# Tensor-engine waits guarding the shared PSUM auxiliary bank across the attention heads and at the end of attention

A Trainium2 kernel in raw Bass, reviewed for correctness before it was run.

## The reference

~~~python
import numpy as np
import jax
import jax.numpy as jnp
def _softmax(x, axis=-1):
    return jax.nn.softmax(x, axis=axis)
def _gelu(x):
    return jax.nn.gelu(x, approximate=True)
def _silu(x):
    return jax.nn.silu(x)
def _sigmoid(x):
    return jax.nn.sigmoid(x)
def _layernorm(x, axis=-1, eps=1e-05):
    m = jnp.mean(x, axis=axis, keepdims=True)
    v = jnp.var(x, axis=axis, keepdims=True)
    return (x - m) / jnp.sqrt(v + eps)
def _scatter_add(tgt, idx, src, axis=0):
    return tgt.at[idx].add(src)
def _segment_sum(src, seg, n):
    return jax.ops.segment_sum(src, seg, n)
kernel_name = 'mk_adaln_d1_jaxref_r8_554dfc'
def setup_inputs(seed: int=0):
    np.random.seed(seed)
    _w = jnp.asarray
    def _L0_attn_setup():
        import jax, jax.numpy as jnp
        import numpy as np
        B, S, D = (2, 256, 128)
        H = 16
        HD = D // H
        def _rope_tables(seq_len, head_dim, dtype):
            pos = jnp.arange(seq_len, dtype=dtype)
            inv = jnp.power(10000.0, -2.0 * jnp.arange(head_dim // 2, dtype=dtype) / head_dim)
            ang = pos[:, None] * inv[None, :]
            cos_pos = jnp.repeat(jnp.cos(ang), 2, axis=-1)
            sin_pos = jnp.repeat(jnp.sin(ang), 2, axis=-1)
            return (cos_pos, sin_pos)
        def _rotate_half_interleaved(x):
            x2 = jnp.stack([-x[..., 1::2], x[..., 0::2]], axis=-1)
            return x2.reshape(x.shape)
        key = jax.random.key(seed)
        ks = jax.random.split(key, 4)
        scale = 1.0 / np.sqrt(D)
        return {'hidden_states': jax.random.normal(ks[0], (B, S, D), jnp.float32), 'Wq': jax.random.normal(ks[1], (D, D), jnp.float32) * scale, 'bq': jnp.zeros((D,), jnp.float32), 'Wk': jax.random.normal(ks[2], (D, D), jnp.float32) * scale, 'bk': jnp.zeros((D,), jnp.float32), 'Wv': jax.random.normal(ks[3], (D, D), jnp.float32) * scale, 'bv': jnp.zeros((D,), jnp.float32)}
    _L0_attn_in = _L0_attn_setup()
    def _L0_ffn_setup():
        import jax, jax.numpy as jnp
        import numpy as np
        import math
        GOLDEN_CENTER = 1.0 / math.e
        GOLDEN_LOWER = 0.5 - math.log(4.0 / 3.0)
        GOLDEN_UPPER = 0.5
        B, T, D = (4, 256, 128)
        E = 8
        I = 512 // (E // 2)
        def _routing_weights(x, Wr, temperature):
            inh = jax.nn.sigmoid(x @ Wr / temperature)
            in_zone = (inh >= GOLDEN_LOWER) & (inh <= GOLDEN_UPPER)
            dist = jnp.abs(inh - GOLDEN_CENTER)
            w = jnp.exp(-dist / 0.1) * in_zone.astype(x.dtype)
            wsum = w.sum(axis=-1, keepdims=True)
            no_expert = wsum < 1e-08
            fb = jnp.exp(-dist / 0.3)
            _, top2 = jax.lax.top_k(fb, 2)
            fb_mask = jax.nn.one_hot(top2, E, dtype=x.dtype).sum(axis=-2)
            fb_w = fb * fb_mask
            fb_w = fb_w / jnp.clip(fb_w.sum(axis=-1, keepdims=True), 1e-08)
            w = jnp.where(no_expert, fb_w, w)
            wsum = w.sum(axis=-1, keepdims=True)
            return w / jnp.clip(wsum, 1e-08)
        key = jax.random.key(seed)
        k = jax.random.split(key, 6)
        s_d = 1.0 / math.sqrt(D)
        s_i = 1.0 / math.sqrt(I)
        return {'x': jax.random.normal(k[0], (B, T, D), jnp.float32), 'Wg': jax.random.normal(k[1], (E, D, I), jnp.float32) * s_d, 'Wu': jax.random.normal(k[2], (E, D, I), jnp.float32) * s_d, 'Wd': jax.random.normal(k[3], (E, I, D), jnp.float32) * s_i, 'Wr': jax.random.normal(k[4], (D, E), jnp.float32) * s_d, 'temperature': jnp.ones((1,), jnp.float32)}
    _L0_ffn_in = _L0_ffn_setup()
    _L0_c = _w((lambda *s: np.random.randn(*s).astype(np.float32) * 0.05)(1, 128))
    _L0_wmod = _w((lambda *s: np.random.randn(*s).astype(np.float32) * 0.05)(128, 6 * 128) * 128 ** (-0.5))
    _d = {'L0_attn_hidden_states': _L0_attn_in['hidden_states'], 'L0_attn_Wq': _L0_attn_in['Wq'], 'L0_attn_bq': _L0_attn_in['bq'], 'L0_attn_Wk': _L0_attn_in['Wk'], 'L0_attn_bk': _L0_attn_in['bk'], 'L0_attn_Wv': _L0_attn_in['Wv'], 'L0_attn_bv': _L0_attn_in['bv'], 'L0_ffn_Wg': _L0_ffn_in['Wg'], 'L0_ffn_Wu': _L0_ffn_in['Wu'], 'L0_ffn_Wd': _L0_ffn_in['Wd'], 'L0_ffn_Wr': _L0_ffn_in['Wr'], 'L0_ffn_temperature': _L0_ffn_in['temperature'], 'L0_c': _L0_c, 'L0_wmod': _L0_wmod}
    _x0 = _d['L0_attn_hidden_states']
    _d['L0_attn_hidden_states'] = jax.random.normal(jax.random.fold_in(jax.random.key(seed), 1), (1, 2048, 128), dtype=_x0.dtype)
    del _x0
    return _d
def reference(L0_attn_hidden_states, L0_attn_Wq, L0_attn_bq, L0_attn_Wk, L0_attn_bk, L0_attn_Wv, L0_attn_bv, L0_ffn_Wg, L0_ffn_Wu, L0_ffn_Wd, L0_ffn_Wr, L0_ffn_temperature, L0_c, L0_wmod):
    def _L0_attn_ref(hidden_states, Wq, bq, Wk, bk, Wv, bv):
        import jax, jax.numpy as jnp
        import numpy as np
        B, S, D = (2, 256, 128)
        H = 16
        HD = D // H
        def _rope_tables(seq_len, head_dim, dtype):
            pos = jnp.arange(seq_len, dtype=dtype)
            inv = jnp.power(10000.0, -2.0 * jnp.arange(head_dim // 2, dtype=dtype) / head_dim)
            ang = pos[:, None] * inv[None, :]
            cos_pos = jnp.repeat(jnp.cos(ang), 2, axis=-1)
            sin_pos = jnp.repeat(jnp.sin(ang), 2, axis=-1)
            return (cos_pos, sin_pos)
        def _rotate_half_interleaved(x):
            x2 = jnp.stack([-x[..., 1::2], x[..., 0::2]], axis=-1)
            return x2.reshape(x.shape)
        b, s, d = hidden_states.shape
        q = hidden_states @ Wq + bq
        k = hidden_states @ Wk + bk
        v = hidden_states @ Wv + bv
        q = q.reshape(b, s, H, HD).transpose(0, 2, 1, 3)
        k = k.reshape(b, s, H, HD).transpose(0, 2, 1, 3)
        v = v.reshape(b, s, H, HD).transpose(0, 2, 1, 3)
        cos_pos, sin_pos = _rope_tables(s, HD, hidden_states.dtype)
        q = q * cos_pos + _rotate_half_interleaved(q) * sin_pos
        k = k * cos_pos + _rotate_half_interleaved(k) * sin_pos
        scores = jnp.einsum('bhqd,bhkd->bhqk', q, k) / jnp.sqrt(jnp.asarray(HD, hidden_states.dtype))
        probs = jax.nn.softmax(scores, axis=-1)
        ctx = jnp.einsum('bhqk,bhkd->bhqd', probs, v)
        ctx = ctx.transpose(0, 2, 1, 3).reshape(b, s, d)
        return ctx
    def _L0_ffn_ref(x, Wg, Wu, Wd, Wr, temperature):
        import jax, jax.numpy as jnp
        import numpy as np
        import math
        GOLDEN_CENTER = 1.0 / math.e
        GOLDEN_LOWER = 0.5 - math.log(4.0 / 3.0)
        GOLDEN_UPPER = 0.5
        B, T, D = (4, 256, 128)
        E = 8
        I = 512 // (E // 2)
        def _routing_weights(x, Wr, temperature):
            inh = jax.nn.sigmoid(x @ Wr / temperature)
            in_zone = (inh >= GOLDEN_LOWER) & (inh <= GOLDEN_UPPER)
            dist = jnp.abs(inh - GOLDEN_CENTER)
            w = jnp.exp(-dist / 0.1) * in_zone.astype(x.dtype)
            wsum = w.sum(axis=-1, keepdims=True)
            no_expert = wsum < 1e-08
            fb = jnp.exp(-dist / 0.3)
            _, top2 = jax.lax.top_k(fb, 2)
            fb_mask = jax.nn.one_hot(top2, E, dtype=x.dtype).sum(axis=-2)
            fb_w = fb * fb_mask
            fb_w = fb_w / jnp.clip(fb_w.sum(axis=-1, keepdims=True), 1e-08)
            w = jnp.where(no_expert, fb_w, w)
            wsum = w.sum(axis=-1, keepdims=True)
            return w / jnp.clip(wsum, 1e-08)
        weights = _routing_weights(x, Wr, temperature)
        gate = jnp.einsum('btd,edi->beti', x, Wg)
        up = jnp.einsum('btd,edi->beti', x, Wu)
        h = jax.nn.silu(gate) * up
        e_out = jnp.einsum('beti,eid->betd', h, Wd)
        out = jnp.einsum('bte,betd->btd', weights, e_out)
        return out
    x = L0_attn_hidden_states
    mod = (_silu(L0_c) @ L0_wmod).reshape(L0_c.shape[0], 6, 1, -1)
    sa, ca, ga, sb, cb, gb = (mod[:, 0], mod[:, 1], mod[:, 2], mod[:, 3], mod[:, 4], mod[:, 5])
    ga = (2 * (ga >= 0) - 1) * jnp.maximum(jnp.abs(ga), 0.25)
    gb = (2 * (gb >= 0) - 1) * jnp.maximum(jnp.abs(gb), 0.25)
    h = _layernorm(x, axis=-1) * (1 + ca) + sa
    x = x + ga * _L0_attn_ref(h, L0_attn_Wq, L0_attn_bq, L0_attn_Wk, L0_attn_bk, L0_attn_Wv, L0_attn_bv)
    h = _layernorm(x, axis=-1) * (1 + cb) + sb
    x = x + gb * _L0_ffn_ref(h, L0_ffn_Wg, L0_ffn_Wu, L0_ffn_Wd, L0_ffn_Wr, L0_ffn_temperature)
    return x
_drawn_inputs = setup_inputs
def setup_inputs(seed=0):
    import zlib
    import numpy as np
    out = dict(_drawn_inputs(seed))
    spreads = {'L0_attn_bq': (0.0, 0.8), 'L0_attn_bk': (0.0, 0.8), 'L0_attn_bv': (0.0, 0.296)}
    factors = {'L0_attn_Wq': 4.054, 'L0_attn_Wk': 3.741, 'L0_attn_Wv': 3.631}
    for name, (base, spread) in spreads.items():
        noise = np.random.default_rng([zlib.crc32(name.encode()), seed]).standard_normal(out[name].shape)
        drawn = base * np.exp(spread * noise) if base else spread * noise
        out[name] = jnp.asarray(drawn.astype(out[name].dtype))
    for name, factor in factors.items():
        out[name] = (out[name] * factor).astype(out[name].dtype)
    return out
~~~

## The kernel before

This version failed with a data race:

~~~text
PsumBankConflict: PSUM bank conflict (core 0): PE WRITE(ps) and the earlier DVE READ(ps) both use PSUM bank 7, partitions 0-31, and nothing orders them: the earlier instruction is DVE instruction #1246 and engine PE is only synchronized with DVE instructions through #1244. Two engines may not access one 2048-byte PSUM bank within the same 32-partition quadrant at the same time, reads included and whether or not their bytes overlap (here partitions 0-127 on DVE and 0-127 on PE): the bank is one single-ported RAM per partition and the hardware does not arbitrate. On trn2 the NEFF runs to completion and NRT reports TRAINIUM_NC_ERROR_TYPE_PSUM_COLLISION (NRT_EXEC_COMPLETED_WITH_ERR, code 1004), a colliding read can return corrupted data and a colliding Activation or DVE write is mostly dropped; measured for every pairing of a PE write, an Activation read or write and a DVE read or write in one block, clean across quadrants and across banks. Order the two with a semaphore wait, or put them on different banks. (neuron-cc's scheduler fences such pairs, in a pass concourse does not run; Tile serializes the accesses to each PSUM bank.)
Prior Instruction I-5418 : DVE TensorTensor wait:S[pch]>=15 out=[dt.float32@ctx_sb_set+112:[[2048, 128], [128, 4], [512, 4], [1, 8]]] in=[dt.float32@ps_set+3584:[[4096, 128], [32, 16], [1, 8]], dt.float32@rsum_set:[[16, 128], [1, 16], [0, 8]]] op=AluOpType.mult  update:S[ctx_ok]++1
[cut]
~~~

~~~python
from contextlib import ExitStack
import numpy as np
import concourse.bass as bass
from concourse import mybir
F32 = mybir.dt.float32
BF16 = mybir.dt.bfloat16
ACT = mybir.ActivationFunctionType
ALU = mybir.AluOpType
AX_X = mybir.AxisListType.X
P = 128
D = 128
S = 2048
H = 16
HD = D // H
NT = S // P
BANK = 512
NB = S // BANK
TPB = BANK // P
E = 8
EI = 128
EPS = 1e-5
SCALE = 1.0 / float(np.sqrt(np.float32(HD)))
SPLITS = 3
BLOCK = HD * SPLITS
ROWS = BLOCK * SPLITS
SHIFT_ROW = 96
SCORE_ROWS = SHIFT_ROW
LEAD = 4
PRO = NT + LEAD
PAIR = 2 * NT
EB, MB, ACC, AUX = 0, 3, 6, 7
RING = 3
PSLOTS = 4
MOPS = 4
def previous(k):
    return k - RING if k >= RING else {0: -2, 1: -1, 2: -3}[k]
def adaln_block(nc, x, wq, bq, wk, bk, wv, bv, wg, wu, wd, wr, temp, c, wmod, cos_t, sin_t, ident, tri, out):
    with ExitStack() as ctx:
        def sb(name, shape, dt=F32):
            return ctx.enter_context(nc.sbuf_tensor(name, shape, dt))
        def sem(name):
            return ctx.enter_context(nc.semaphore(name))
        split_dram = nc.dram_tensor("qk_split_scratch", [2, D, SPLITS, S], BF16).ap()
        ps = ctx.enter_context(nc.psum_tensor("ps", [P, 8, BANK], F32))
        x_sb = sb("x_sb", [P, NT, D])
        w_sb = sb("w_sb", [P, 5, D])
        b_row = sb("b_row", [1, 5, D])
        b_col = sb("b_col", [P, 4])
        id_f = sb("id_f", [P, P])
        id_b = sb("id_b", [P, P], BF16)
        ones_row = sb("ones_row", [1, P])
        wmod_sb = sb("wmod_sb", [P, 6 * D])
        cs = sb("cs", [P, 8])
        silu_b = sb("silu_b", [P, P])
        mod = sb("mod", [P, 6])
        gate_raw = sb("gate_raw", [P, 2, D])
        gate_sgn = sb("gate_sgn", [P, 2, D])
        gate_abs = sb("gate_abs", [P, 2, D])
        gate = sb("gate", [P, 2, D])
        wg_sb = sb("wg_sb", [P, E, EI])
        wu_sb = sb("wu_sb", [P, E, EI])
        wd_sb = sb("wd_sb", [P, E, D])
        wr_sb = sb("wr_sb", [P, E])
        temp_sb = sb("temp_sb", [P, 2])
        tri_sb = sb("tri_sb", [P, E, E])
        stats = sb("stats", [P, NT, 6])
        mv = sb("mv", [P, NT, 2])
        var_e = sb("var_e", [P, NT])
        mhalf = sb("mhalf", [P, NT])
        rstd = sb("rstd", [P, NT])
        z_sb = sb("z_sb", [P, NT, D])
        hT = sb("hT", [P, S])
        v_sb = sb("v_sb", [P, NT, D])
        parts = sb("parts", [P, 2, SPLITS, S], BF16)
        m_q = sb("m_q", [P, 2, S], BF16)
        m_k = sb("m_k", [P, 2, S], BF16)
        e_q = sb("e_q", [P, 2, S], BF16)
        e_k = sb("e_k", [P, 2, S], BF16)
        probs = sb("probs", [P, PSLOTS, S])
        v_head = sb("v_head", [P, 2, NT, 32])
        m_part = sb("m_part", [P, 2, NT, NB])
        m_neg = sb("m_neg", [P, NT])
        m_rest = sb("m_rest", [P, NT])
        m_split = sb("m_split", [P, SPLITS * NT], BF16)
        mT = sb("mT", [SPLITS * NT, P], BF16)
        cx = sb("cx", [P, BANK])
        rsum = sb("rsum", [P, TPB, NB])
        ctx_sb = sb("ctx_sb", [P, NT, D])
        cos_sb, sin_sb = probs[:, 0, :], probs[:, 1, :]
        qk_f = probs[:, 2, :]
        qk_t = probs[:, 3, :]
        rt = sb("rt", [P, 14, NT * E])
        cmp = sb("cmp", [P, 2, NT * E * E])
        rs2 = sb("rs2", [P, 8, NT])
        sg = [probs[:, 0, i * BANK:(i + 1) * BANK] for i in range(2)]
        hh = [probs[:, 1, i * BANK:(i + 1) * BANK] for i in range(2)]
        y_sb = probs[:, 2, :].rearrange("p (t d) -> p t d", d=D)
        o_sb = probs[:, 3, :].rearrange("p (t d) -> p t d", d=D)
        names = ("x_in w_in b_in c_in mod_in t_in f_in id_in  ones dch ach pch gch "
                 "stat_ok rstd_ok z_ok zT hT_ok w_rot col_mm col_ok mod_mm mod_ok gate_mm silu_ok "
                 "e1 proj rope part1 rest1 part2 part3 split_out vproj v_ok "
                 "setm0 setm1 sete0 sete1 shift0 shift1 pad_ok "
                 "s_full p_done m_full m_done pv_done m_ready mT_mm mT_ok cx_ok cxT ctx_ok vh_ok "
                 "x1_ok stat2_ok rstd2_ok z2_ok zT2 hT2_ok log_mm sig_in sig_e wexp_in wexp route_ok "
                 "gu_mm silu_done h_ok down_mm comb_ok y_ok out_ok")
        s = {n: sem(n) for n in names.split()}
        def W(eng, name, value):
            if isinstance(value, int) and value <= 0:
                return
            eng.wait_ge(s[name], value)
        block = ctx.enter_context(nc.Block())
        def operand_rows(sp, dst_q, dst_k, b, h, done):
            h8 = h * HD
            qs = split_dram[0, bass.ds(h8, HD)] if not isinstance(h, int) else split_dram[0, h8:h8 + HD]
            ks = split_dram[1, bass.ds(h8, HD)] if not isinstance(h, int) else split_dram[1, h8:h8 + HD]
            for i in range(SPLITS):
                rows = slice(i * BLOCK, (i + 1) * BLOCK)
                sp.dma_start(dst_q[rows, b, :],
                             qs[:, i:i + 1, :].broadcast_to([HD, SPLITS, S])).then_inc(s[done], 16)
                sp.dma_start(dst_k[rows, b, :], ks.rearrange("d j n -> (d j) n")).then_inc(s[done], 16)
        SET = 2 * SPLITS * 16
        @block.sync
        def _(sp):
            for i in range(4):
                t = slice(i * TPB, (i + 1) * TPB)
                sp.dma_start(x_sb[:, t, :], x[0].rearrange("(t p) d -> p t d", p=P)[:, t, :]).then_inc(s["x_in"], 16)
            sp.dma_start(cos_sb, cos_t).then_inc(s["t_in"], 16)
            sp.dma_start(sin_sb, sin_t).then_inc(s["t_in"], 16)
            sp.dma_start(wg_sb[:], wg.rearrange("e d i -> d e i")).then_inc(s["f_in"], 16)
            sp.dma_start(wu_sb[:], wu.rearrange("e d i -> d e i")).then_inc(s["f_in"], 16)
            sp.dma_start(wd_sb[:], wd.rearrange("e i d -> i e d")).then_inc(s["f_in"], 16)
            sp.dma_start(wr_sb[:], wr).then_inc(s["f_in"], 16)
            sp.dma_start(temp_sb[:, 0:1], temp.rearrange("(a b) -> a b", a=1).broadcast_to([P, 1])).then_inc(s["f_in"], 16)
            sp.dma_start(tri_sb[:], tri).then_inc(s["f_in"], 16)
            for qk in range(2):
                W(sp, "part3", NB * (qk + 1))
                W(sp, "part2", NB * (qk + 1))
                W(sp, "part1", NB * (qk + 1))
                sp.dma_start(split_dram[qk], parts[:, qk]).then_inc(s["split_out"], 16)
            W(sp, "split_out", 32)
            W(sp, "pad_ok", 8)
            operand_rows(sp, m_q, m_k, 0, 0, "setm0")
            operand_rows(sp, m_q, m_k, 1, 1, "setm1")
            operand_rows(sp, e_q, e_k, 0, 0, "sete0")
            def shift_rows(h, b):
                W(sp, "mT_ok", h + 1)
                sp.dma_start(e_q[SHIFT_ROW:SHIFT_ROW + SPLITS, b, :].rearrange("i (t p) -> i t p", p=P),
                             mT[:]).then_inc(s[f"shift{b}"], 16)
            shift_rows(0, 0)
            def pair(p, last=False):
                if not last:
                    W(sp, "m_done", (2 * p + 1) * NT * NB)
                    operand_rows(sp, m_q, m_k, 0, 2 * p + 2, "setm0")
                W(sp, "pv_done", 2 * p * NT)
                operand_rows(sp, e_q, e_k, 1, 2 * p + 1, "sete1")
                shift_rows(2 * p + 1, 1)
                if not last:
                    W(sp, "m_done", (2 * p + 2) * NT * NB)
                    operand_rows(sp, m_q, m_k, 1, 2 * p + 3, "setm1")
                    W(sp, "pv_done", (2 * p + 1) * NT)
                    operand_rows(sp, e_q, e_k, 0, 2 * p + 2, "sete0")
                    shift_rows(2 * p + 2, 0)
            loop_pairs(sp, pair)
            W(sp, "out_ok", NB)
            for i in range(NB):
                t = slice(i * TPB, (i + 1) * TPB)
                sp.dma_start(out[0].rearrange("(t p) d -> p t d", p=P)[:, t, :], o_sb[:, t, :]).then_inc(s["y_ok"], 16)
            W(sp, "y_ok", 16 * NB)
        @block.gpsimd
        def _(pool):
            nc.gpsimd.memset(mhalf[:], -0.5).then_inc(s["pad_ok"], 1)
            W(pool, "pad_ok", 1)
            W(pool, "stat_ok", 1)
            nc.gpsimd.tensor_tensor(rstd[:], var_e[:], mhalf[:], ALU.pow).then_inc(s["rstd_ok"], 1)
            W(pool, "rstd_ok", 1)
            pads = [(m_q[64:96, :, :].bitcast(F32), 0.0), (m_k[64:96, :, :].bitcast(F32), 0.0),
                    (e_q[64:128, :, :].bitcast(F32), 0.0), (e_k[64:128, :, :].bitcast(F32), 0.0),
                    (e_k[SHIFT_ROW:SHIFT_ROW + SPLITS, :, :], 1.0),
                    (v_head[:], 0.0), (v_head[:, :, :, HD:HD + 1], 1.0)]
            for n, (buf, value) in enumerate(pads):
                nc.gpsimd.memset(buf, value).then_inc(s["pad_ok"], 1)
                W(pool, "pad_ok", n + 2)
            W(pool, "v_ok", NB)
            def pair(p, last=False):
                for b in range(2):
                    h = 2 * p + b
                    W(pool, "pv_done", (h - 1) * NT)
                    src = v_sb[:, :, h * HD:(h + 1) * HD] if isinstance(h, int) else v_sb[:, :, bass.ds(h * HD, HD)]
                    nc.gpsimd.tensor_copy(v_head[:, b, :, 0:HD], src).then_inc(s["vh_ok"], 1)
            loop_pairs(pool, pair)
            W(pool, "stat2_ok", 1)
            nc.gpsimd.tensor_tensor(rstd[:], var_e[:], mhalf[:], ALU.pow).then_inc(s["rstd2_ok"], 1)
        @block.scalar
        def _(act):
            act.dma_start(cs[:, 0:1], c.rearrange("a d -> d a")).then_inc(s["c_in"], 16)
            act.dma_start(wmod_sb[:], wmod).then_inc(s["mod_in"], 16)
            act.dma_start(id_f[:], ident).then_inc(s["id_in"], 16)
            for i, w in ((0, wq), (2, wk), (4, wv)):
                act.dma_start(w_sb[:, i, :], w).then_inc(s["w_in"], 16)
            for i, b in ((0, bq), (2, bk), (4, bv)):
                act.dma_start(b_row[0:1, i, :], b.rearrange("(a d) -> a d", a=1)).then_inc(s["b_in"], 16)
            W(act, "c_in", 16)
            nc.scalar.activation(cs[:, 1:2], cs[:, 0:1], ACT.Exp, scale=-1.0).then_inc(s["e1"], 1)
            W(act, "id_in", 16)
            nc.scalar.copy(id_b[:], id_f[:]).then_inc(s["ach"], 1)
            W(act, "mod_ok", 1)
            for n in range(NB):
                W(act, "zT", n + 1)
                nc.scalar.activation(hT[:, n * BANK:(n + 1) * BANK], ps[:, n, :], ACT.Identity,
                                     bias=mod[:, 0:1], scale=mod[:, 1:2]).then_inc(s["hT_ok"], 1)
            for n in range(NB):
                W(act, "vproj", n + 1)
                nc.scalar.copy(v_sb[:, n * TPB:(n + 1) * TPB, :],
                               ps[:, 4 + n, :].rearrange("p (t d) -> p t d", d=D)).then_inc(s["v_ok"], 1)
            for qk in range(2):
                for n in range(NB):
                    col = slice(n * BANK, (n + 1) * BANK)
                    W(act, "rope", qk * NB + n + 1)
                    nc.scalar.copy(parts[:, qk, 0, col], qk_f[:, col]).then_inc(s["part1"], 1)
                    W(act, "rest1", qk * NB + n + 1)
                    nc.scalar.copy(parts[:, qk, 1, col], qk_t[:, col]).then_inc(s["part2"], 1)
            def shift_copy(h):
                W(act, "mT_mm", h + 1)
                W(act, f"shift{(h - 1) % 2}", 16 * ((h - 1) // 2 + 1)) if isinstance(h, int) else None
                nc.scalar.copy(mT[:], ps[0:SPLITS * NT, AUX, 0:P // 2].bitcast(BF16)).then_inc(s["mT_ok"], 1)
            W(act, "part3", 2 * NB)
            shift_copy(0)
            def pair(p, last=False):
                for k in range(PAIR):
                    step = p * PAIR + k
                    if k in (PAIR // 2 - 2, PAIR - 2) and not (last and k > NT):
                        b = 1 if k < NT else 0
                        h = 2 * p + (1 if k < NT else 2)
                        W(act, "mT_mm", h + 1)
                        W(act, f"shift{1 - b}", 16 * (p + 1))
                        nc.scalar.copy(mT[:], ps[0:SPLITS * NT, AUX, 0:P // 2].bitcast(BF16)).then_inc(s["mT_ok"], 1)
                    W(act, "pv_done", step - PSLOTS + 1)
                    for j in range(NB):
                        q = 4 * k + j
                        W(act, "s_full", p * PAIR * NB + q + 1)
                        nc.scalar.activation(probs[:, k % PSLOTS, j * BANK:(j + 1) * BANK],
                                             ps[:, EB + q % RING, :], ACT.Exp, scale=SCALE).then_inc(s["p_done"], 1)
                    if k % NT == 0 and not (isinstance(p, int) and p == 0 and k == 0):
                        h = 2 * p + k // NT - 1
                        W(act, "pv_done", (h + 1) * NT)
                        W(act, "cxT", h)
                        nc.scalar.copy(cx[:], ps[:, ACC, :]).then_inc(s["cx_ok"], 1)
            loop_pairs(act, pair)
            W(act, "pv_done", H * NT)
            W(act, "cxT", H - 1)
            nc.scalar.copy(cx[:], ps[:, ACC, :]).then_inc(s["cx_ok"], 1)
            for n in range(NB):
                W(act, "zT2", n + 1)
                nc.scalar.activation(hT[:, n * BANK:(n + 1) * BANK], ps[:, n, :], ACT.Identity,
                                     bias=mod[:, 3:4], scale=mod[:, 4:5]).then_inc(s["hT2_ok"], 1)
            W(act, "sig_in", 1)
            nc.scalar.activation(rt[:, 1], rt[:, 0], ACT.Exp).then_inc(s["sig_e"], 1)
            W(act, "wexp_in", 1)
            nc.scalar.activation(rt[:, 5], rt[:, 4], ACT.Exp, scale=-1.0 / 0.1).then_inc(s["wexp"], 1)
            nc.scalar.activation(rt[:, 6], rt[:, 4], ACT.Exp, scale=-1.0 / 0.3).then_inc(s["wexp"], 1)
            for n in range(NB * E):
                W(act, "gu_mm", n + 1)
                W(act, "h_ok", n - 1)
                nc.scalar.activation(sg[n % 2], ps[:, 2 * (n % 2), :], ACT.Silu).then_inc(s["silu_done"], 1)
        @block.vector
        def _(dve):
            count = [0]
            def link(ins):
                count[0] += 1
                ins.then_inc(s["dch"], 1)
                dve.wait_ge(s["dch"], count[0])
            nc.vector.memset(ones_row[:], 1.0).then_inc(s["ones"], 1)
            for n in range(NB):
                W(dve, "x_in", 16 * NB)
                for t in range(n * TPB, (n + 1) * TPB):
                    last = nc.vector.bn_stats(stats[:, t, :], x_sb[:, t, :])
            link(last)
            for t in range(NT):
                last = nc.vector.bn_aggr(mv[:, t, :], stats[:, t, :])
            link(last)
            nc.vector.tensor_scalar(var_e[:], mv[:, :, 1], EPS, None, ALU.add).then_inc(s["stat_ok"], 1)
            W(dve, "e1", 1)
            link(nc.vector.tensor_scalar(cs[:, 2:3], cs[:, 1:2], 1.0, None, ALU.add))
            link(nc.vector.reciprocal(cs[:, 3:4], cs[:, 2:3]))
            link(nc.vector.tensor_tensor(cs[:, 4:5], cs[:, 0:1], cs[:, 3:4], ALU.mult))
            nc.vector.tensor_copy(silu_b[:], cs[:, 4:5].broadcast_to([P, P])).then_inc(s["silu_ok"], 1)
            W(dve, "w_in", 48)
            W(dve, "b_in", 48)
            for i in (0, 2):
                for src, dst in ((w_sb[:, i, :], w_sb[:, i + 1, :]), (b_row[0:1, i, :], b_row[0:1, i + 1, :])):
                    sv = src.rearrange("p (m e) -> p m e", e=2)
                    dv = dst.rearrange("p (m e) -> p m e", e=2)
                    nc.vector.tensor_scalar(dv[:, :, 0], sv[:, :, 1], -1.0, None, ALU.mult).then_inc(s["w_rot"], 1)
                    nc.vector.tensor_copy(dv[:, :, 1], sv[:, :, 0]).then_inc(s["w_rot"], 1)
            W(dve, "rstd_ok", 1)
            for t in range(NT):
                nc.vector.tensor_scalar(z_sb[:, t, :], x_sb[:, t, :], mv[:, t, 0:1], rstd[:, t:t + 1],
                                        ALU.subtract, ALU.mult).then_inc(s["z_ok"], 1)
            W(dve, "mod_mm", 1)
            link(nc.vector.tensor_copy(mod[:], ps[:, 7, 0:6]))
            nc.vector.tensor_scalar(mod[:].rearrange("p (a b) -> p a b", b=3)[:, :, 1],
                                    mod[:].rearrange("p (a b) -> p a b", b=3)[:, :, 1], 1.0, None,
                                    ALU.add).then_inc(s["mod_ok"], 1)
            W(dve, "gate_mm", 1)
            link(nc.vector.tensor_copy(gate_raw[:], ps[:, 6, 0:2 * D].rearrange("p (a d) -> p a d", a=2)))
            W(dve, "col_mm", 1)
            nc.vector.tensor_copy(b_col[:], ps[:, 5, 0:4]).then_inc(s["col_ok"], 1)
            link(nc.vector.tensor_scalar(gate_abs[:], gate_raw[:], -1.0, None, ALU.mult))
            link(nc.vector.tensor_tensor(gate_abs[:], gate_abs[:], gate_raw[:], ALU.max))
            link(nc.vector.tensor_scalar(gate_abs[:], gate_abs[:], 0.25, None, ALU.max))
            link(nc.vector.tensor_scalar(gate_sgn[:], gate_raw[:], 0.0, 2.0, ALU.is_ge, ALU.mult))
            link(nc.vector.tensor_scalar(gate_sgn[:], gate_sgn[:], -1.0, None, ALU.add))
            link(nc.vector.tensor_tensor(gate[:], gate_sgn[:], gate_abs[:], ALU.mult))
            W(dve, "col_ok", 1)
            W(dve, "t_in", 32)
            for qk in range(2):
                for n in range(NB):
                    i = qk * NB + n
                    col = slice(n * BANK, (n + 1) * BANK)
                    W(dve, "proj", i + 1)
                    bank = 2 * (i % 2)
                    W(dve, "part2", i - NB + 1)
                    link(nc.vector.scalar_tensor_tensor(qk_f[:, col], ps[:, bank, :], b_col[:, 2 * qk:2 * qk + 1],
                                                        cos_sb[:, col], ALU.add, ALU.mult))
                    link(nc.vector.scalar_tensor_tensor(qk_t[:, col], ps[:, bank + 1, :], b_col[:, 2 * qk + 1:2 * qk + 2],
                                                        sin_sb[:, col], ALU.add, ALU.mult))
                    nc.vector.tensor_tensor(qk_f[:, col], qk_f[:, col], qk_t[:, col], ALU.add).then_inc(s["rope"], 1)
                    W(dve, "part1", i + 1)
                    nc.vector.tensor_tensor(qk_t[:, col], qk_f[:, col], parts[:, qk, 0, col],
                                            ALU.subtract).then_inc(s["rest1"], 1)
                    W(dve, "part2", i + 1)
                    nc.vector.tensor_tensor(parts[:, qk, 2, col], qk_t[:, col], parts[:, qk, 1, col],
                                            ALU.subtract).then_inc(s["part3"], 1)
            base = count[0]
            def chain(ins, h, n):
                ins.then_inc(s["dch"], 1)
                dve.wait_ge(s["dch"], base + h * MOPS + n + 1)
            def max_step(m, b, k, before=0):
                for j in range(NB):
                    W(dve, "m_full", m * NB + j + 1)
                    nc.vector.tensor_reduce(m_part[:, b, k % NT, j:j + 1], ps[:, MB + (NB * before + j) % RING, :],
                                            AX_X, ALU.max).then_inc(s["m_done"], 1)
            def max_head(h, b):
                W(dve, "m_done", (h + 1) * NT * NB)
                W(dve, "mT_mm", h)
                chain(nc.vector.tensor_reduce(m_neg[:], m_part[:, b], AX_X, ALU.max, negate=True), h, 0)
                chain(nc.vector.tensor_copy(m_split[:, 0:NT], m_neg[:]), h, 1)
                chain(nc.vector.tensor_tensor(m_rest[:], m_neg[:], m_split[:, 0:NT], ALU.subtract), h, 2)
                chain(nc.vector.tensor_copy(m_split[:, NT:2 * NT], m_rest[:]), h, 3)
                nc.vector.tensor_tensor(m_split[:, 2 * NT:3 * NT], m_rest[:], m_split[:, NT:2 * NT],
                                        ALU.subtract).then_inc(s["m_ready"], 1)
            def normalise(h):
                W(dve, "cxT", h + 1)
                aux = ps[:, AUX, :].rearrange("p (c j r) -> p c j r", c=TPB, r=32)
                nc.vector.reciprocal(rsum[:], aux[:, :, :, HD]).then_inc(s["pch"], 1)
                W(dve, "pch", h + 1)
                dst = ctx_sb[:, :, h * HD:(h + 1) * HD] if isinstance(h, int) else ctx_sb[:, :, bass.ds(h * HD, HD)]
                nc.vector.tensor_tensor(dst.rearrange("p (j c) d -> p c j d", c=TPB), aux[:, :, :, 0:HD],
                                        rsum[:].unsqueeze(3).broadcast_to([P, TPB, NB, HD]),
                                        ALU.mult).then_inc(s["ctx_ok"], 1)
            for m in range(PRO):
                max_step(m, m // NT, m, m)
                if m == NT - 1:
                    max_head(0, 0)
            def pair(p, last=False):
                for k in range(PAIR):
                    m = k + PRO
                    if not last or m < PAIR:
                        max_step(p * PAIR + m, (m // NT) % 2, m, k)
                        if m % NT == NT - 1:
                            max_head(2 * p + m // NT, (m // NT) % 2)
                    if k % NT == 2 and not (isinstance(p, int) and p == 0 and k == 2):
                        normalise(2 * p + k // NT - 1)
            loop_pairs(dve, pair)
            normalise(H - 1)
            count[0] = base + H * MOPS
            W(dve, "ctx_ok", H)
            link(nc.vector.tensor_tensor(ctx_sb[:], ctx_sb[:], gate[:, 0:1, :].broadcast_to([P, NT, D]), ALU.mult))
            link(nc.vector.tensor_tensor(x_sb[:], x_sb[:], ctx_sb[:], ALU.add))
            for t in range(NT):
                last = nc.vector.bn_stats(stats[:, t, :], x_sb[:, t, :])
            link(last)
            for t in range(NT):
                last = nc.vector.bn_aggr(mv[:, t, :], stats[:, t, :])
            link(last)
            nc.vector.tensor_scalar(var_e[:], mv[:, :, 1], EPS, None, ALU.add).then_inc(s["stat2_ok"], 1)
            W(dve, "f_in", 96)
            link(nc.vector.reciprocal(temp_sb[:, 1:2], temp_sb[:, 0:1]))
            W(dve, "rstd2_ok", 1)
            for t in range(NT):
                nc.vector.tensor_scalar(z_sb[:, t, :], x_sb[:, t, :], mv[:, t, 0:1], rstd[:, t:t + 1],
                                        ALU.subtract, ALU.mult).then_inc(s["z2_ok"], 1)
            def te(i):
                return rt[:, i].rearrange("p (t e) -> p t e", e=E)
            def wide(a):
                return a.unsqueeze(2).broadcast_to([P, NT, E])
            W(dve, "log_mm", 1)
            nc.vector.tensor_scalar(rt[:, 0], ps[:, 7, 0:NT * E], temp_sb[:, 1:2], -1.0, ALU.mult,
                                    ALU.mult).then_inc(s["sig_in"], 1)
            W(dve, "sig_e", 1)
            link(nc.vector.tensor_scalar(rt[:, 2], rt[:, 1], 1.0, None, ALU.add))
            link(nc.vector.reciprocal(rt[:, 3], rt[:, 2]))
            lower = float(0.5 - np.log(4.0 / 3.0))
            center = float(1.0 / np.e)
            link(nc.vector.tensor_scalar(rt[:, 0], rt[:, 3], -center, None, ALU.add))
            link(nc.vector.tensor_scalar(rt[:, 1], rt[:, 0], -1.0, None, ALU.mult))
            nc.vector.tensor_tensor(rt[:, 4], rt[:, 0], rt[:, 1], ALU.max).then_inc(s["wexp_in"], 1)
            link(nc.vector.tensor_scalar(rt[:, 7], rt[:, 3], lower, None, ALU.is_ge))
            link(nc.vector.tensor_scalar(rt[:, 8], rt[:, 3], 0.5, None, ALU.is_le))
            link(nc.vector.tensor_tensor(rt[:, 7], rt[:, 7], rt[:, 8], ALU.mult))
            W(dve, "wexp", 2)
            link(nc.vector.tensor_tensor(rt[:, 9], rt[:, 5], rt[:, 7], ALU.mult))
            link(nc.vector.tensor_reduce(rs2[:, 0], te(9), AX_X, ALU.add))
            link(nc.vector.tensor_scalar(rs2[:, 1], rs2[:, 0], 1e-8, None, ALU.is_lt))
            link(nc.vector.tensor_scalar(rs2[:, 2], rs2[:, 1], -1.0, 1.0, ALU.mult, ALU.add))
            mine = te(6).unsqueeze(3).broadcast_to([P, NT, E, E])
            other = te(6).unsqueeze(2).broadcast_to([P, NT, E, E])
            cm = [cmp[:, i].rearrange("p (t a b) -> p t a b", a=E, b=E) for i in range(2)]
            link(nc.vector.tensor_tensor(cm[0], other, mine, ALU.is_gt))
            link(nc.vector.tensor_tensor(cm[1], other, mine, ALU.is_equal))
            link(nc.vector.tensor_tensor(cm[1], cm[1], tri_sb[:].unsqueeze(1).broadcast_to([P, NT, E, E]), ALU.mult))
            link(nc.vector.tensor_tensor(cmp[:, 0], cmp[:, 0], cmp[:, 1], ALU.add))
            link(nc.vector.tensor_reduce(rt[:, 10], cmp[:, 0].rearrange("p (t b) -> p t b", b=E), AX_X, ALU.add))
            link(nc.vector.tensor_scalar(rt[:, 11], rt[:, 10], 2.0, None, ALU.is_lt))
            link(nc.vector.tensor_tensor(rt[:, 11], rt[:, 11], rt[:, 6], ALU.mult))
            link(nc.vector.tensor_reduce(rs2[:, 3], te(11), AX_X, ALU.add))
            link(nc.vector.tensor_scalar(rs2[:, 3], rs2[:, 3], 1e-8, None, ALU.max))
            link(nc.vector.reciprocal(rs2[:, 4], rs2[:, 3]))
            link(nc.vector.tensor_tensor(te(11), te(11), wide(rs2[:, 4]), ALU.mult))
            link(nc.vector.tensor_tensor(te(11), te(11), wide(rs2[:, 1]), ALU.mult))
            link(nc.vector.tensor_tensor(te(9), te(9), wide(rs2[:, 2]), ALU.mult))
            link(nc.vector.tensor_tensor(rt[:, 9], rt[:, 9], rt[:, 11], ALU.add))
            link(nc.vector.tensor_reduce(rs2[:, 5], te(9), AX_X, ALU.add))
            link(nc.vector.tensor_scalar(rs2[:, 5], rs2[:, 5], 1e-8, None, ALU.max))
            link(nc.vector.reciprocal(rs2[:, 6], rs2[:, 5]))
            link(nc.vector.tensor_tensor(te(12), te(9), wide(rs2[:, 6]), ALU.mult))
            def combine(n):
                W(dve, "down_mm", n + 1)
                W(dve, "comb_ok", TPB * n)
                e, tb = n % E, n // E
                for c in range(TPB):
                    t = tb * TPB + c
                    src = ps[:, 4 + n % 2, c * D:(c + 1) * D]
                    wt = te(12)[:, t, e:e + 1]
                    if e == 0:
                        last = nc.vector.tensor_scalar(y_sb[:, t, :], src, wt, None, ALU.mult)
                    else:
                        last = nc.vector.scalar_tensor_tensor(y_sb[:, t, :], src, wt, y_sb[:, t, :], ALU.mult, ALU.add)
                    last.then_inc(s["comb_ok"], 1)
                if e == E - 1:
                    W(dve, "comb_ok", TPB * (n + 1))
                    t = slice(tb * TPB, (tb + 1) * TPB)
                    link(nc.vector.tensor_tensor(y_sb[:, t, :], y_sb[:, t, :],
                                                 gate[:, 1:2, :].broadcast_to([P, TPB, D]), ALU.mult))
                    nc.vector.tensor_tensor(o_sb[:, t, :], x_sb[:, t, :], y_sb[:, t, :], ALU.add).then_inc(s["out_ok"], 1)
            for n in range(NB * E):
                W(dve, "silu_done", n + 1)
                W(dve, "down_mm", n - 1)
                nc.vector.tensor_tensor(hh[n % 2], sg[n % 2], ps[:, 2 * (n % 2) + 1, :], ALU.mult).then_inc(s["h_ok"], 1)
                if n >= 1:
                    combine(n - 1)
            combine(NB * E - 1)
        @block.tensor
        def _(pe):
            mm = nc.tensor.matmul
            W(pe, "id_in", 16)
            W(pe, "silu_ok", 1)
            W(pe, "mod_in", 16)
            for i in range(6):
                last = mm(ps[:, 7, i:i + 1], wmod_sb[:, i * D:(i + 1) * D], cs[:, 4:5], start=True, stop=True)
            last.then_inc(s["mod_mm"], 1)
            for i, g in enumerate((2, 5)):
                last = mm(ps[:, 6, i * D:(i + 1) * D], silu_b[:], wmod_sb[:, g * D:(g + 1) * D], start=True, stop=True)
            last.then_inc(s["gate_mm"], 1)
            W(pe, "w_rot", 8)
            W(pe, "ones", 1)
            for i in range(4):
                last = mm(ps[:, 5, i:i + 1], b_row[0:1, i, :], ones_row[0:1, 0:1], start=True, stop=True)
            last.then_inc(s["col_mm"], 1)
            for n in range(NB):
                W(pe, "z_ok", (n + 1) * TPB)
                for c in range(TPB):
                    last = nc.tensor.transpose(ps[:, n, c * P:(c + 1) * P], z_sb[:, n * TPB + c, :], id_f[:])
                last.then_inc(s["zT"], 1)
            W(pe, "col_ok", 1)
            W(pe, "dch", 6)
            for n in range(NB):
                W(pe, "hT_ok", n + 1)
                for c in range(TPB):
                    t = n * TPB + c
                    dst = ps[:, 4 + n, c * D:(c + 1) * D]
                    mm(dst, hT[:, t * P:(t + 1) * P], w_sb[:, 4, :], start=True, stop=False)
                    last = mm(dst, ones_row[:], b_row[0:1, 4, :], start=False, stop=True)
                last.then_inc(s["vproj"], 1)
            for i in range(2 * NB):
                qk, n = i // NB, i % NB
                W(pe, "rope", i - 1)
                for r in range(2):
                    last = mm(ps[:, 2 * (i % 2) + r, :], w_sb[:, 2 * qk + r, :], hT[:, n * BANK:(n + 1) * BANK],
                              start=True, stop=True)
                last.then_inc(s["proj"], 1)
            def score(b, k, j, n, prev):
                W(pe, "m_done", prev)
                mm(ps[:, MB + n % RING, :], m_q[0:SCORE_ROWS, b, k * P:(k + 1) * P],
                   m_k[0:SCORE_ROWS, b, j * BANK:(j + 1) * BANK], start=True, stop=True).then_inc(s["m_full"], 1)
            def shift_transpose(h):
                W(pe, "m_ready", h + 1)
                W(pe, "ctx_ok", h - 2 if isinstance(h, int) else h - 2)
                nc.tensor.transpose(ps[0:SPLITS * NT, AUX, 0:P // 2].bitcast(BF16), m_split[:], id_b[:]).then_inc(s["mT_mm"], 1)
            def sums_transpose(h):
                W(pe, "cx_ok", h + 1)
                W(pe, "mT_ok", h + 2 if True else 0)
                for c in range(TPB):
                    last = nc.tensor.transpose(ps[:, AUX, c * P:(c + 1) * P], cx[:, c * P:(c + 1) * P], id_f[:])
                last.then_inc(s["cxT"], 1)
            W(pe, "pad_ok", 8)
            W(pe, "v_ok", NB)
            W(pe, "rope", 2 * NB)
            W(pe, "ach", 1)
            for m in range(PRO):
                if m % NT == 0:
                    W(pe, f"setm{m // NT}", SET)
                for j in range(NB):
                    n = NB * m + j
                    score(m // NT, m % NT, j, n, n - RING + 1)
                if m == NT + 2:
                    shift_transpose(0)
            def values(step, k):
                b = (k // NT) % 2
                kt = k % NT
                W(pe, "p_done", (step + 1) * NB)
                for j in range(NB):
                    last = mm(ps[32 * j:32 * j + 32, ACC, :], v_head[:, b, kt, :],
                              probs[:, k % PSLOTS, j * BANK:(j + 1) * BANK], start=(kt == 0), stop=(kt == NT - 1))
                last.then_inc(s["pv_done"], 1)
            def pair(p, last=False):
                first = isinstance(p, int) and p == 0
                for k in range(PAIR):
                    m = k + PRO
                    b = k // NT
                    if k % NT == 0:
                        W(pe, f"sete{b}", SET * (p + 1))
                        W(pe, f"shift{b}", 16 * (p + 1))
                    do_max = not last or m < PAIR
                    if do_max and m % NT == 0:
                        W(pe, f"setm{(m // NT) % 2}", SET * (p + m // PAIR + 1))
                    for j in range(NB):
                        q = NB * k + j
                        W(pe, "p_done", p * PAIR * NB + previous(q) + 1)
                        mm(ps[:, EB + q % RING, :], e_k[:, b, (k % NT) * P:(k % NT + 1) * P],
                           e_q[:, b, j * BANK:(j + 1) * BANK], start=True, stop=True).then_inc(s["s_full"], 1)
                        if do_max:
                            score((m // NT) % 2, m % NT, j, q, (p * PAIR + PRO) * NB + previous(q) + 1)
                    if k == 0:
                        if not first:
                            values(p * PAIR - 1, PAIR - 1)
                    else:
                        if (k - 1) % NT == 0:
                            W(pe, "vh_ok", 2 * p + b + 1)
                            W(pe, "cx_ok", 2 * p + b)
                        values(p * PAIR + k - 1, k - 1)
                    if k % NT == 2 and not (first and k == 2):
                        sums_transpose(2 * p + b - 1)
                    if k % NT == NT - 3 and not (last and b == 1):
                        shift_transpose(2 * p + b + 1)
            loop_pairs(pe, pair)
            values(H * NT - 1, PAIR - 1)
            W(pe, "cx_ok", H)
            for cc in range(TPB):
                lastmm = nc.tensor.transpose(ps[:, AUX, cc * P:(cc + 1) * P], cx[:, cc * P:(cc + 1) * P], id_f[:])
            lastmm.then_inc(s["cxT"], 1)
            for n in range(NB):
                W(pe, "z2_ok", (n + 1) * TPB)
                for cc in range(TPB):
                    lastmm = nc.tensor.transpose(ps[:, n, cc * P:(cc + 1) * P], z_sb[:, n * TPB + cc, :], id_f[:])
                lastmm.then_inc(s["zT2"], 1)
            W(pe, "hT2_ok", NB)
            for t in range(NT):
                lastmm = mm(ps[:, 7, t * E:(t + 1) * E], hT[:, t * P:(t + 1) * P], wr_sb[:], start=True, stop=True)
            lastmm.then_inc(s["log_mm"], 1)
            def down(n):
                W(pe, "h_ok", n + 1)
                W(pe, "comb_ok", TPB * (n - 1))
                for cc in range(TPB):
                    lastmm = mm(ps[:, 4 + n % 2, cc * D:(cc + 1) * D], hh[n % 2][:, cc * P:(cc + 1) * P],
                                wd_sb[:, n % E, :], start=True, stop=True)
                lastmm.then_inc(s["down_mm"], 1)
            for n in range(NB * E):
                e, col = n % E, slice((n // E) * BANK, (n // E + 1) * BANK)
                W(pe, "h_ok", n - 1)
                mm(ps[:, 2 * (n % 2), :], wg_sb[:, e, :], hT[:, col], start=True, stop=True)
                mm(ps[:, 2 * (n % 2) + 1, :], wu_sb[:, e, :], hT[:, col], start=True, stop=True).then_inc(s["gu_mm"], 1)
                if n >= 1:
                    down(n - 1)
            down(NB * E - 1)
def loop_pairs(eng, pair):
    pair(0)
    if LOOP:
        with eng.Fori(1, H // 2 - 1) as p:
            pair(p)
    else:
        for p in range(1, H // 2 - 1):
            pair(p)
    pair(H // 2 - 1, last=True)
LOOP = False
_INS = ["L0_attn_hidden_states", "L0_attn_Wq", "L0_attn_bq", "L0_attn_Wk", "L0_attn_bk", "L0_attn_Wv", "L0_attn_bv",
        "L0_ffn_Wg", "L0_ffn_Wu", "L0_ffn_Wd", "L0_ffn_Wr", "L0_ffn_temperature", "L0_c", "L0_wmod"]
def tables():
    pos = np.arange(S, dtype=np.float32)
    inv = np.power(10000.0, -2.0 * np.arange(HD // 2) / HD).astype(np.float32)
    ang = (pos[None, :] * np.repeat(inv, 2)[:, None]).astype(np.float32).astype(np.float64)
    cos_t = np.tile(np.cos(ang), (H, 1)).astype(np.float32)
    sin_t = np.tile(np.sin(ang), (H, 1)).astype(np.float32)
    before = np.tril(np.ones((E, E), np.float32), -1)
    return {"cos": cos_t, "sin": sin_t, "ident": np.eye(P, dtype=np.float32),
            "tri": np.broadcast_to(before, (P, E, E)).copy()}
def kernel(**inputs):
    import concourse.bacc as bacc
    from concourse.bass_utils import run_bass_kernel_spmd
    nc = bacc.Bacc("TRN2", target_bir_lowering=False, num_devices=1)
    arrays, args = {}, []
    for name, a in [(n, np.ascontiguousarray(inputs[n])) for n in _INS] + list(tables().items()):
        arrays[f"in_{name}_dram"] = a
        args.append(nc.dram_tensor(f"in_{name}_dram", a.shape, mybir.dt.from_np(a.dtype), kind="ExternalInput").ap())
    args.append(nc.dram_tensor("out_0_dram", (1, S, D), F32, kind="ExternalOutput").ap())
    adaln_block(nc, *args)
    r = run_bass_kernel_spmd(nc, [arrays], core_ids=[0])
    return r.results[0]["out_0_dram"]
~~~

## The change

The kernel is a hand-synchronised adaLN block: 16-head attention with a three-way bf16 split of q and k, followed by a routed eight-expert FFN. PSUM bank 7 (`AUX`) is shared in turn by the transposed row maxima and by the transposed context that the vector engine normalises. The change makes each maximum transpose wait for every normalisation already due. It also adds a `ctx_ok` wait before the last context transpose, so that the tensor engine never writes the bank while the vector engine still reads it.

~~~diff
--- before.py
+++ after.py
@@ -504,13 +504,13 @@
                 mm(ps[:, MB + n % RING, :], m_q[0:SCORE_ROWS, b, k * P:(k + 1) * P],
                    m_k[0:SCORE_ROWS, b, j * BANK:(j + 1) * BANK], start=True, stop=True).then_inc(s["m_full"], 1)
             def shift_transpose(h):
                 W(pe, "m_ready", h + 1)
-                W(pe, "ctx_ok", h - 2 if isinstance(h, int) else h - 2)
+                W(pe, "ctx_ok", h - 1)
                 nc.tensor.transpose(ps[0:SPLITS * NT, AUX, 0:P // 2].bitcast(BF16), m_split[:], id_b[:]).then_inc(s["mT_mm"], 1)
             def sums_transpose(h):
                 W(pe, "cx_ok", h + 1)
-                W(pe, "mT_ok", h + 2 if True else 0)
+                W(pe, "mT_ok", h + 2)
                 for c in range(TPB):
                     last = nc.tensor.transpose(ps[:, AUX, c * P:(c + 1) * P], cx[:, c * P:(c + 1) * P], id_f[:])
                 last.then_inc(s["cxT"], 1)
             W(pe, "pad_ok", 8)
@@ -565,8 +565,9 @@
                         shift_transpose(2 * p + b + 1)
             loop_pairs(pe, pair)
             values(H * NT - 1, PAIR - 1)
             W(pe, "cx_ok", H)
+            W(pe, "ctx_ok", H - 1)
             for cc in range(TPB):
                 lastmm = nc.tensor.transpose(ps[:, AUX, cc * P:(cc + 1) * P], cx[:, cc * P:(cc + 1) * P], id_f[:])
             lastmm.then_inc(s["cxT"], 1)
             for n in range(NB):
~~~

## The check

The check is the build for the chip, then a run in the instruction-level simulator with its race detector on. The run must end, and the outputs must be finite and agree with the reference within bounds. The ways it can end:

A. it passes
B. a data race: two accesses to the same memory (SBUF, PSUM or DRAM) that nothing orders, a PSUM bank conflict among them
C. a semaphore race: a wait that different increments can meet, or an increment or clear that is not ordered with a wait and can change what the wait sees
D. deadlock or hang: instructions wait on each other for ever, whether the build finds the cycle, the simulator stops, or the run times out
E. NaN or inf turns up in an output or on the way
F. wrong values: finite, but they differ from the reference by more than the check allows
G. a read of memory that was never written or still holds another tile's data, or an access out of bounds
H. the build refuses the kernel: no space, an operand or instruction that the hardware rules do not allow, or a check of the builder such as low-precision accumulation
I. the chip stops the program with an error

## The review, before the run

**Bank 7, where the last version failed.** The reported reader writes `ctx_sb+112`. 112 is 14·8, so it is `normalise(14)`. The writer is the transpose for head 15 after the loop.

In the last pair DVE's max steps stop at k=11 and `normalise(14)` runs at k=18. No later DVE semaphore reached PE before that write. `W(pe, "ctx_ok", H - 1)` needs 15 increments, which are normalisations 0 to 14, so it orders the pair.

**Bank 7 inside the loop.**
- In head g, `sums_transpose(g-1)` runs at local step 2 and `shift_transpose(g+1)` at step 13. The new wait is `ctx_ok >= g`, so `normalise(g-1)` is finished.
- `sums_transpose(h)` follows `shift_transpose(h+1)`, which waited for `ctx_ok >= h`. It also waits `mT_ok >= h+2`, which covers ACT's copy out of the bank.
- `shift_transpose(1)` follows ACT's first copy through `shift0`, which PE awaits at the start of pair 0.
- The last transpose follows mT copy 15, because `sums_transpose(14)` waited for `mT_ok >= 16`.

**Deadlock.** `shift_transpose(h)` already waited for `m_ready >= h+1`. DVE signals that at local step 11, after the normalisation at step 2, so the stronger wait blocks nothing new. The added final wait needs only `normalise(14)`, whose `cxT >= 15` comes from an earlier PE instruction. For h=0 and h=1 the value is at most 0, and `W` skips it.

**Code after attention, which the earlier run had not reached.**
- `count[0] = base + H * MOPS`: `max_head` runs 16 times with four chained increments each, so the `dch` count resumes correctly.
- `zT2` writes banks 0–3. The exp reads are covered by `p_done` 1024, and DVE's bank 3 reads precede `z2_ok`.
- Logits reuse bank 7. PE has waited `z2_ok` 16, which follows `normalise(15)` in DVE order.
- FFN weights: PE has no direct `f_in` wait, but DVE waits 96 (six DMAs) before `z2_ok`, so the order carries over.
- Gate and up banks: `W(pe, "h_ok", n - 1)` means h(n-2) has read `up`, and that h waited for `silu_done`. For n=0 and n=1, `hT2_ok` 4 covers banks 0–3.
- `sg` is guarded by `h_ok >= n-1` and `hh` by `down_mm >= n-1`.
- Down banks 4 and 5 are guarded by `comb_ok >= 4(n-1)`, so combine(n-2) is over.
- Reading y again is guarded by `comb_ok >= 4n`.
- The FFN order does not cycle. PE issues gu(n) then down(n-1), and DVE issues h(n) then combine(n-1). down(2) needs only h(2) and combine(0).
- `probs` is reused as `sg`, `hh`, `y_sb` and `o_sb`. All PV reads ended before `pv_done` 256, and DVE follows them through `cxT` and `log_mm`.
- Output: `out_ok` reaches 4, and `y_ok` reaches 64 over four DMAs.

**Layout and numerics.**
- Transposed column `c*128+32*j+r` maps to tile `4*j+c`, which matches the `(j c)` view of `ctx_sb`. Column `HD` holds the softmax sum, from the ones column of `v_head`.
- The split rows give all nine products of q and k parts. Rows 96–98 subtract the row maximum, so the exponent is near 0 at most and the sum is not zero.
- The rank test (`is_gt`, plus `is_equal` with the lower triangle) reproduces top-2, including ties. Routing fallback and clips match the reference.
- Modulation columns 1 and 4 get the +1, and gates use columns 2 and 5.
- The FFN reads nothing unwritten: 16 logit blocks fill columns 0–127 of bank 7.

**Least trusted place.** The router's zone test on `rt[:, 3]` is discontinuous at 0.5 and at the lower bound. Rounding from sharp softmax scores could flip a token's expert. With logit errors near 1e-5 over 16384 values, well under one flip is expected. The `ACT.Silu` path is also first exercised here.

Operands and shapes are unchanged from a version that built.

Chances: A 0.86, B 0.04, C 0.01, D 0.02, E 0.01, F 0.04, G 0.01, H 0.005, I 0.005.

Forecast: A

## The result

The version passed the check.

## Why

**The pair that failed before.** The earlier report names a vector-engine read of bank 7 that writes `ctx_sb_set+112`. Since 112 is 14·8 and the wait is `S[pch]>=15`, the reader is `normalise(14)`. The PE instruction is cut from the message. A write to bank 7 over partitions 0-127, issued after that read, fits the transposes of head 15 that follow `loop_pairs(pe, pair)`.

The numbering agrees. In the last pair (p=7), `max_head(15, ...)` runs at k=11 and ends with the `m_ready` increment. The next DVE instructions in code order are the two of `normalise(14)`, at k=18. PE was synchronised through #1244, and the read is #1246. So #1244 fits the `m_ready` instruction and #1246 the multiply.

**Why only the last head was open.** Inside the loop, `sums_transpose(h)` comes after `shift_transpose(h + 1)`. That call waits for `m_ready >= h + 2`, which DVE signals after `normalise(h - 1)`. The `m_done` waits in `score` give the same order while the max steps last, but `do_max` drops them after k=11 of the last pair. For the last head, `not (last and b == 1)` skips the shift transpose, and its wait goes too. `W(pe, "cx_ok", H)` orders PE behind ACT's copy into `cx`, and ACT waits on no DVE semaphore in the head loop. The added `W(pe, "ctx_ok", H - 1)` needs 15 increments, those of `normalise(0)` to `normalise(14)`, and so restores the order.

**The wait inside the loop.** `W(pe, "ctx_ok", h - 1)` asks for `normalise(h - 2)`. The `m_ready` wait just above it already implies this by DVE program order, and the earlier run's reported failure lay at head 14's read. The tighter count makes the dependency explicit. The final wait is the one that mattered. No run has either edit alone, so this division rests on the code and the report.

**Why neither wait hangs.** `normalise(14)` needs `cxT >= 15`, which `sums_transpose(14)` raises earlier in PE's order. `normalise(h - 2)` needs `cxT >= h - 1`, raised in local step 2 of the same head in which `shift_transpose(h)` runs at step 13.

**Slips that would have broken it (not run).**
- `ctx_ok >= H - 2` at the end is met by `normalise(13)`, so the reported pair stays unordered.
- `ctx_ok >= H` deadlocks. PE would wait before its last transpose for `normalise(15)`, which waits for `cxT >= 16` from that transpose.
- `ctx_ok >= h` in `shift_transpose` deadlocks at h=1. It runs in head 0 and needs `normalise(0)`, which needs `sums_transpose(0)` in head 1.

**The other user of bank 7.** ACT's copy into `mT` reads it too. `W(pe, "mT_ok", h + 2)` covers copies 0 to h+1. At h=14 that is all 16, so the last transpose needs no further `mT_ok` wait.

**After attention.** Logits reuse bank 7 only after `z2_ok` reaches 16, which DVE raises after `normalise(15)`. The FFN alternates banks 0-3 under `h_ok >= n - 1` and banks 4-5 under `comb_ok >= 4(n - 1)`. The passing run shows this part finishing with agreeing values.

**Not settled.** The margin against the bound is not shown, nor how close any router value comes to 0.5 or to the lower limit. The `eng.Fori` path is not run, because `LOOP = False`.

## On a chip

The Trainium skill's page "ScalarE: Activation LUTs" reports `exp` off by up to 165 ULP. The router's tests `ALU.is_ge` and `ALU.is_le` on `rt[:, 3]` could turn such an error into a different expert choice for a token near a limit. That follows from the page and the code; no chip run is shown.

## The review in hindsight

The forecast of A was right. The deciding step was reading `ctx_sb+112` as 14·8 and counting that `W(pe, "ctx_ok", H - 1)` "needs 15 increments, which are normalisations 0 to 14". It then checked that the `cxT` increment `normalise(14)` waits for comes from a PE instruction issued earlier, so the added wait does not deadlock.

There is one gap in the explanation. The review states that DVE's max steps stop at k=11, which ends the `m_done` waits, and that no later DVE semaphore reached PE. It does not name the other guard involved: `if k % NT == NT - 3 and not (last and b == 1)`, which drops the shift transpose and its `m_ready` wait. It also takes the order inside the loop from the tighter `ctx_ok` wait, which is sound. Its own deadlock paragraph shows that `m_ready` already comes after the normalisation, so that edit was redundant for the order.

The estimate of router flips was an assumption about error size. The pass is consistent with it, but does not measure it.

## What to carry to other kernels

When a loop's last trip skips a step, list the waits that go with it and ask which later access relied on them; here the last pair drops the later score steps with their `m_done` waits and the last shift transpose with its `m_ready` wait, and no wait left after them ordered PE behind the vector engine's read. For a counted wait, name the instruction that makes the last needed increment, then check that it covers the conflicting access and does not depend on the instruction behind the wait. PSUM order is owed per bank and 32-partition quadrant, reads included, so list every engine that touches a shared bank.
